# A change to a kernel

A Trainium2 kernel in raw Bass. Each change is traced through the code before it is run; then its result is given, and at the end why.

## The inputs

From the reference program:

~~~python
kernel_name = 'mk_lm_tower_d1_tok_ids2048_r4_0e961c'
~~~

The reference program's inputs, by name, type and shape:

~~~text
x: int32 [2, 1024]
L0_tok_emb_table: float32 [128, 512]
L0_tok_norm_weight: float32 [512]
L0_tok_proj_weight: float32 [512, 512]
L0_attn_wq: float32 [512, 512]
L0_attn_wk: float32 [512, 128]
L0_attn_wv: float32 [512, 128]
L0_attn_wo: float32 [512, 512]
L0_ffn_w_gate: float32 [2048, 512]
L0_ffn_w_up: float32 [2048, 512]
L0_ffn_w_down: float32 [512, 2048]
~~~

## The kernel

This version passes the check below. Parts that the changes do not touch are left out, as marked.

~~~python
import concourse.bass as bass
from concourse import mybir
from contextlib import ExitStack
ALU = mybir.AluOpType
ACT = mybir.ActivationFunctionType
AX = mybir.AxisListType
F32 = mybir.dt.float32
F16 = mybir.dt.float16
BF16 = mybir.dt.bfloat16
I32 = mybir.dt.int32
ABSMAX = bass.bass_isa.ReduceOp.max
P = 128
B, SEQ, VOCAB, D = 2, 1024, 128, 512
HEADS, KV, HD = 32, 8, 16
HID = 2048
TOK = B * SEQ
DC = D // P
HC = HID // P
TILES = TOK // P
BLK = 256
TPB = BLK // P
BLOCKS = TOK // BLK
REP = HEADS // KV
GT = KV
GB = GT * TPB
GW = REP * VOCAB
PVW = 2 * HD + 1
SLOTS = HC + 4 * TPB
H0_SLOT, Y_SLOT, YT_SLOT, WO_SLOT, DEV_SLOT, NORM_SLOT, XN_SLOT = (9, 18), (11, 19), (13, 20), (14, 21), (15, 22), (16, 22), (17, 23)
PIECES = [(w, c, p) for w in range(3) for p in ("scale", "split") for c in range(4)]
RING = 3
EPS_RMS, EPS_LN = 1e-6, 1e-5
NEG = -3.0e38
X_UP = 2.0 ** 11
C_UP = 32.0
TINY = 1e-30
U_MAX, U_RED, U_SPLIT, D_BOUND, D_RED = [0, 1, 2, 3], 4, [5, 6, 7, 8], [9, 10, 11, 12], 14
RSQRT_MAGIC = float(0x5F3759DF - (1 << 22) - (1 << 31))
NEWTON = 3
LN_STEPS = 3 + 2 + 2 * NEWTON
def lm_block(nc, x_row, x_col, emb, nw, projT, wq, wk, wv, wo, wgT, wuT, wdT, out):
    ctx = ExitStack()
    with ctx:
        def sb(name, width, dt):
            return ctx.enter_context(nc.sbuf_tensor(name, [P, width], dt))
        def sem(name):
            return ctx.enter_context(nc.semaphore(name))
# ... lines 48 to 57 left out
        Wo = sb("wo_split", 2 * DC * D, F16)
# ... lines 59 to 61 left out
        Va3 = Va[:, :].rearrange("p (g c) -> p g c", g=KV)
        OT = sb("onehot_T", TOK, F16)
        Cn = sb("counts", TILES * VOCAB, F16)
        Pen = sb("unseen_penalty", TILES * VOCAB, BF16)
        xT = sb("xn_T_split", 2 * DC * BLK, F16)
        xTh, xTl = (xT[:, i * DC * BLK:(i + 1) * DC * BLK].rearrange("p (c n) -> p c n", c=DC) for i in (0, 1))
        T = [sb(f"weights{i}", GW, F32) for i in range(4)]
# ... lines 69 to 76 left out
        xn = sb("xn", D, F32)
        th = [sb(f"tanh{i}", BLK, F32) for i in range(2)]
        ffn = sb("ffn_results", 2 * D + 4 * BLK, F32)
# ... lines 80 to 84 left out
        ident = sb("ident", P, F32)
        st = sb("ln_stats", 16, F32)
        sc = sb("scales", 48, F32)
        pm = sb("part_max", 40, F32)
        u32 = Us[:, :].bitcast(F32)
        d32 = Ds[:, :].bitcast(F32)
        t_KE = u32[:, 0:4096].rearrange("p (m h v) -> p m h v", m=4, h=8)
        t_proj = u32[:, 4096:6144].rearrange("p (k n) -> p k n", k=DC)
        t_wq = u32[:, 6144:8192].rearrange("p (k n) -> p k n", k=DC)
        t_wo = d32[:, 0:2048]
        t_abs = PVs[0][:, 0:1024].bitcast(F16)
        t_emb, t_en, t_sq, t_h0, t_xt = (d32[:, 2048 + 512 * i:2560 + 512 * i] for i in range(5))
        t_eT = d32[:, 4608:5120].rearrange("p (k u) -> p k u", k=DC)
        t_xtT = d32[:, 5120:5632].rearrange("p (k u) -> p k u", k=DC)
        t_qT = d32[:, 5632:6144].rearrange("p (k u) -> p k u", k=DC)
        t_wk = d32[:, 6144:6656].rearrange("p (k n) -> p k n", k=DC)
        t_wv = d32[:, 6656:7168].rearrange("p (k n) -> p k n", k=DC)
        t_wkr = T[0], T[1], T[2], T[3]
        t_on = Gs[:, 0:2048].bitcast(BF16)
        t_xb = Gs[:, 2048:6144].bitcast(I32)
        g32 = Gs[:, 6144:].bitcast(F32)
        t_iota_r, t_iota_c, t_xc, t_nw, t_mask = (g32[:, 0:128], g32[:, 128:129], g32[:, 132:148],
                                                  g32[:, 148:152], g32[:, 152:160])
        t_xci = g32[:, 160:176].bitcast(I32)
        t_tri, t_ones = (g32[:, 192 + 64 * i:256 + 64 * i].bitcast(BF16) for i in (0, 1))
        stage = [gated[:, 0:4096].bitcast(F32), gated[:, 4096:8192].bitcast(F32), ffn[:, 0:HID]]
        bank = [ctx.enter_context(nc.psum_tensor(f"bank{i}", [P, 512], F32)) for i in range(8)]
        b_S, b_tail, b_WT, b_PV = bank[:4]
        b_ffn = bank[4:]
        x_in, emb_in, proj_in, qkv_in, wo_in = (sem(n) for n in ("x_in", "emb_in", "proj_in", "qkv_in", "wo_in"))
        stage_in = [sem(f"stage{i}_in") for i in range(RING)]
        stage_used = [sem(f"stage{i}_used") for i in range(RING)]
        consts = sem("consts")
        passed = sem("waits_passed")
        cstep = sem("const_step")
        vstep, astep = sem("vector_step"), sem("scalar_step")
        onehot = sem("onehot")
        cnt_up = sem("counts_scaled")
        cnt_mm, cnt_ev = sem("counts_mm"), sem("counts_evacuated")
        tab = {n: sem("tab_" + n) for n in ("ssq1", "en", "eT_mm", "eT", "proj", "ssq2", "h0", "h0hi", "xt", "xtT_mm", "xtT",
                                            "wkr", "q_mm", "k_mm", "v_mm", "q", "ke", "s_mm", "maxes", "reduced",
                                            "vwo", "scaled", "hi", "lo", "vone", "fmax")}
        split_hi, split_lo = ([sem(f"{w}_{half}") for w in ("gate", "up", "down")] for half in ("hi", "lo"))
        red = [sem(f"{w}_reduced") for w in ("gate", "up", "down")]
        bound = [sem(f"{w}_bound") for w in ("gate", "up", "down")]
        scaled = [sem(f"{w}_scaled") for w in ("gate", "up", "down")]
# ... lines 131 to 144 left out
        POW = dict(S=0, V=1, wo=2, g=3, u=4, d=5)
        def pw(n):
            return sc[:, POW[n]:POW[n] + 1]
        def col(i):
            return sc[:, i:i + 1]
        s_S, s_V, s_wo, s_g, s_u, s_d = (col(8 + i) for i in range(6))
        c_exp, c_nexp, c_vo, c_tanh, c_out, c_tmp = (col(16 + i) for i in range(6))
        def grp(ap):
            return ap.rearrange("p (h v) -> p h v", h=REP)
        def piece_src(i):
            w, c, _ = PIECES[i]
            if w < 2:
                return (wgT, wuT)[w][c * P:(c + 1) * P, :]
            return wdT.rearrange("(j p) n -> p j n", p=P)[:, 4 * c:4 * c + 4, :]
        def piece_dst(i, half):
            w, c, _ = PIECES[i]
            at = half * DC * HID + c * HID
            return (Gs, Us, Ds)[w][:, at:at + HID]
        def wait_apart(eng, signal, value):
            eng.wait_ge(signal, value)
            eng.sem_inc(passed, 1)
        def arrived(eng, i):
            eng.wait_ge(stage_in[i % RING], 16 * (i // RING + 1))
        def piece(w, purpose, c):
            return PIECES.index((w, c, purpose))
        block = ctx.enter_context(nc.Block())
        @block.sync
        def _(sp):
            sp.sem_inc(fin_rdy, TPB)
            for k in range(TPB):
                sp.sem_inc(stored[k], 16)
            sp.dma_start(t_xci, x_col).then_inc(x_in, 16)
            sp.dma_start(t_xb, x_row.partition_broadcast(P)).then_inc(x_in, 16)
            sp.dma_start(t_emb, emb).then_inc(emb_in, 16)
            sp.dma_start(t_nw, nw).then_inc(emb_in, 16)
            sp.dma_start(t_proj, projT.rearrange("(k p) n -> p k n", p=P)).then_inc(proj_in, 16)
            sp.dma_start(t_wk, wk.rearrange("(k p) n -> p k n", p=P)).then_inc(qkv_in, 16)
            sp.dma_start(t_wq, wq.rearrange("(k p) n -> p k n", p=P)).then_inc(qkv_in, 16)
            sp.dma_start(t_wv, wv.rearrange("(k p) n -> p k n", p=P)).then_inc(qkv_in, 16)
            sp.dma_start(t_wo.rearrange("p (k n) -> p k n", k=DC),
                         wo.rearrange("(k p) n -> p k n", p=P)).then_inc(wo_in, 16)
            for i, (w, _, _) in enumerate(PIECES):
                if i >= RING:
                    sp.wait_ge(stage_used[i % RING], i // RING)
                dst = stage[i % RING]
                if w == 2:
                    dst = dst.rearrange("p (j n) -> p j n", j=4)
                sp.dma_start(dst, piece_src(i)).then_inc(stage_in[i % RING], 16)
            with sp.Fori(0, BLOCKS) as m:
                for k in range(TPB):
                    sp.wait_ge(fin_rdy, m * TPB + TPB + k + 1)
                    sp.dma_start(out[bass.ds(m * BLK + k * P, P), :], outs[k][:, :]).then_inc(stored[k], 16)
            for k in range(TPB):
                sp.wait_ge(stored[k], 16 * BLOCKS + 16)
        @block.gpsimd
        def _(pool):
# ... lines 201 to 222 left out
                                     .broadcast_to([P, KV, REP, HD]))
            last.then_inc(tab["wkr"], 1)
            pool.wait_ge(tab["maxes"], 1)
            g.partition_all_reduce(pm[:, 16:20], pm[:, 0:4], P, ABSMAX).then_inc(tab["reduced"], 1)
            def reduce_bound(w):
                pool.wait_ge(bound[w], 4 if w == 2 else 1)
                if w == 2:
                    g.partition_all_reduce(pm[:, 24:28], pm[:, 4:8], P, ABSMAX).then_inc(red[w], 1)
                else:
                    g.partition_all_reduce(pm[:, 20:21], pm[:, 12:13], P, ABSMAX).then_inc(red[w], 1)
            def prep(s):
                if s == U_RED:
                    reduce_bound(1)
                if s == D_RED:
                    reduce_bound(2)
            def slots(n, att, ffn, m):
                if ffn:
                    pool.wait_ge(fin_rdy, m * TPB + TPB)
                    wait_apart(pool, h1_rdy, m * TPB + TPB)
                    g.tensor_copy(h1c[0][:, :], h1n[0][:, :])
                    g.tensor_copy(h1c[1][:, :], h1n[1][:, :]).then_inc(h1_cp, 1)
                for s in range(SLOTS):
                    if att and s < GB:
                        k = s // GT
                        wait_apart(pool, exp_done, n * GB + s + 1)
                        w = grp(T[s % 4][:, :])
                        cs = Cn[:, bass.ds(n * BLK + k * P, P)].unsqueeze(1).broadcast_to([P, REP, VOCAB])
                        g.tensor_tensor(w, w, cs, ALU.mult).then_inc(w_rdy, 1)
                    if ffn and 1 <= s <= HC:
                        j = s - 1
                        pool.wait_ge(gt_hi, m * HC + j + 1)
                        g.tensor_tensor(gtl[:, j, :], g2[j % 2][:, :], gth[:, j, :], ALU.subtract).then_inc(gt_lo, 1)
                    for k in range(TPB):
                        if att and s == Y_SLOT[k]:
                            pool.wait_ge(pv_ev, n * GB + GT * k + GT)
                            if not isinstance(n, int) or n * TPB + k > 0:
                                pool.wait_ge(yt_rdy, n * TPB + k)
                            pv = PVs[k][:, :].rearrange("p (h c) -> p h c", h=HEADS)
                            yv = y[:, :].rearrange("p (h d) -> p h d", h=HEADS)
                            g.tensor_tensor(yv, pv[:, :, 0:HD], pv[:, :, HD:2 * HD], ALU.add).then_inc(num_rdy, 1)
                            pool.wait_ge(num_rdy, n * TPB + k + 1)
                            pool.wait_ge(rd_rdy, n * TPB + k + 1)
                            g.tensor_tensor(yv, yv, rden[k][:, :].unsqueeze(2).broadcast_to([P, HEADS, HD]),
                                            ALU.mult).then_inc(y_rdy, 1)
                    if not ffn:
                        prep(s)
# ... lines 269 to 273 left out
        def _(act):
            a = nc.scalar
            act.wait_ge(emb_in, 32)
            a.activation(t_sq, t_emb, ACT.Square, accum_out=st[:, 0:1]).then_inc(tab["ssq1"], 1)
            for i in range(4):
                act.wait_ge(cnt_mm, i + 1)
                a.activation(Cn[:, i * 512:(i + 1) * 512], bank[i][:, :], ACT.Copy, scale=C_UP).then_inc(cnt_up, 1)
            act.wait_ge(tab["proj"], 1)
            act.wait_ge(tab["ssq1"], 1)
            a.activation(t_sq, bank[5][:, :], ACT.Square, accum_out=st[:, 1:2]).then_inc(tab["ssq2"], 1)
            act.wait_ge(tab["h0"], 1)
            a.activation(H0[:, 0:D], t_h0, ACT.Copy, scale=X_UP).then_inc(tab["h0hi"], 1)
            act.wait_ge(wo_in, 16)
            a.activation(t_abs, t_wo, ACT.Abs,
                         accum_out=pm[:, 2:3]).then_inc(tab["fmax"], 1)
            act.wait_ge(tab["xtT_mm"], 1)
            a.activation(t_xtT.rearrange("p k u -> p (k u)"), bank[4][:, :], ACT.Copy).then_inc(tab["xtT"], 1)
            act.wait_ge(tab["q_mm"], 1)
            a.activation(t_qT.rearrange("p k u -> p (k u)"), bank[6][:, :], ACT.Copy).then_inc(tab["q"], 1)
            act.wait_ge(tab["scaled"], 1)
            for i in range(8):
                a.activation(Sh[:, i * 512:(i + 1) * 512], bank[i][:, :], ACT.Copy, scale=s_S).then_inc(tab["hi"], 1)
            vs = xn[:, 0:P].rearrange("p (g d) -> p g d", g=KV)
            a.activation(Va3[:, :, 0:HD], vs, ACT.Copy, scale=s_V).then_inc(tab["hi"], 1)
            a.activation(Wo[:, 0:DC * D], t_wo, ACT.Copy, scale=s_wo).then_inc(tab["hi"], 1)
            def split_high(w, c):
                i = piece(w, "split", c)
                arrived(act, i)
                if c == 0 and w:
                    act.wait_ge(scaled[w], 1)
                a.activation(piece_dst(i, 0), stage[i % RING], ACT.Copy,
                             scale=(s_g, s_u, s_d)[w]).then_inc(split_hi[w], 1)
            def prep(s):
                if s in U_SPLIT:
                    split_high(1, U_SPLIT.index(s))
                if s in D_BOUND:
                    c = D_BOUND.index(s)
                    i = piece(2, "scale", c)
                    arrived(act, i)
                    a.activation(stage[i % RING], stage[i % RING], ACT.Abs,
                                 accum_out=pm[:, 4 + c:5 + c]).then_inc(bound[2], 1)
                    act.wait_ge(bound[2], c + 1)
                    act.sem_inc(stage_used[i % RING], 1)
            for c in range(4):
                split_high(0, c)
            def slots(n, att, ffn, m):
                for s in range(SLOTS):
                    if ffn and 1 <= s <= HC:
                        j = s - 1
                        act.wait_ge(gu_rdy, m * HC + j + 1)
                        if j > 1:
                            act.wait_ge(a_rdy, m * HC + j - 1)
                        a.activation(th[j % 2][:, :], b_ffn[j % 4][:, 0:BLK], ACT.Tanh, scale=c_tanh).then_inc(th_rdy, 1)
                    if att and 2 <= s < GB + 2:
                        q = s - 2
                        act.wait_ge(wt_rdy, n * GB + q + 1)
                        if not isinstance(n, int) or n * GB + q - 1 > 0:
                            act.wait_ge(pv_rdy, n * GB + q - 1)
                        a.activation(WTh[q % 2][:, :], b_WT[:, :], ACT.Copy).then_inc(wt_hi, 1)
                    if att and s < GB:
                        act.wait_ge(bias_rdy, n * GB + s + 1)
                        for h in range(REP):
                            t = T[s % 4][:, h * VOCAB:(h + 1) * VOCAB]
                            last = a.activation(t, t, ACT.Exp, bias=nm[s % 4][:, h:h + 1], scale=c_exp)
                        last.then_inc(exp_done, 1)
                    if att and 3 <= s < GB + 3:
                        k, hg = divmod(s - 3, GT)
                        act.wait_ge(pv_rdy, n * GB + s - 2)
                        if hg == 0 and (not isinstance(n, int) or n * TPB + k - 1 > 0):
                            act.wait_ge(y_rdy, n * TPB + k - 1)
                        w = REP * PVW
                        a.activation(PVs[k][:, hg * w:(hg + 1) * w], b_PV[:, 0:w], ACT.Copy).then_inc(pv_ev, 1)
                    if ffn and 1 <= s <= HC:
                        j = s - 1
                        act.wait_ge(g2_rdy, m * HC + j + 1)
                        a.activation(gth[:, j, :], g2[j % 2][:, :], ACT.Copy).then_inc(gt_hi, 1)
                    for k in range(TPB):
                        if att and s == H0_SLOT[k]:
                            act.wait_ge(h0_rdy, n * TPB + k + 1)
                            if not isinstance(n, int) or n * TPB + k > 0:
                                act.wait_ge(h1_rdy, n * TPB + k)
                            a.activation(h0s[:, :], b_tail[:, :], ACT.Copy, scale=1.0 / X_UP).then_inc(h0_ev, 1)
                        if att and s == YT_SLOT[k]:
                            act.wait_ge(yt_rdy, n * TPB + k + 1)
                            if not isinstance(n, int) or n * TPB + k > 0:
                                act.wait_ge(wo_rdy, n * TPB + k)
                            a.activation(yT[:, 0:D], b_tail[:, :], ACT.Copy).then_inc(yt_hi, 1)
                        if att and s == XN_SLOT[k]:
                            act.wait_ge(xt_rdy, n * TPB + k + 1)
                            if ffn:
                                act.wait_ge(gu_rdy, m * HC + HC)
                            a.activation(xTh[:, :, k * P:(k + 1) * P],
                                         b_tail[:, :].rearrange("p (c n) -> p c n", c=DC),
                                         ACT.Copy, scale=X_UP).then_inc(xt_hi, 1)
                    if not ffn:
                        prep(s)
# ... lines 370 to 376 left out
        def _(dve):
            v = nc.vector
            steps = [0]
            def link(ins):
                steps[0] += 1
                ins.then_inc(vstep, 1)
                dve.wait_ge(vstep, steps[0])
            def rsqrt(half, y0, tmp, chain):
                chain(v.tensor_scalar(tmp.bitcast(I32), half.bitcast(I32), 1, None, ALU.logical_shift_right))
                chain(v.tensor_scalar(y0.bitcast(I32), tmp.bitcast(I32), -1.0, RSQRT_MAGIC, ALU.mult, ALU.add))
                for _ in range(NEWTON):
                    chain(v.scalar_tensor_tensor(tmp, y0, y0, half, ALU.mult, ALU.mult))
                    chain(v.scalar_tensor_tensor(y0, tmp, 1.5, y0, ALU.subtract, ALU.mult))
            dve.wait_ge(x_in, 32)
            dve.wait_ge(consts, 1)
            link(v.tensor_copy(t_xc, t_xci))
            v.tensor_tensor(t_on.rearrange("p (t u) -> p t u", t=TILES),
                            t_iota_r.unsqueeze(1).broadcast_to([P, TILES, VOCAB]),
                            t_xc.unsqueeze(2).broadcast_to([P, TILES, VOCAB]), ALU.is_equal).then_inc(onehot, 1)
            v.tensor_scalar(OT[:, :], t_xb, t_iota_c, None, ALU.is_equal).then_inc(onehot, 1)
            dve.wait_ge(tab["ssq1"], 1)
            link(v.tensor_scalar(st[:, 2:3], st[:, 0:1], 0.5 / D, 0.5 * EPS_RMS, ALU.mult, ALU.add))
            rsqrt(st[:, 2:3], st[:, 3:4], st[:, 13:14], link)
            v.tensor_scalar(t_en, t_emb, st[:, 3:4], None, ALU.mult).then_inc(tab["en"], 1)
            dve.wait_ge(tab["eT_mm"], 1)
            v.tensor_tensor(t_eT, bank[4][:, :].rearrange("p (k u) -> p k u", k=DC),
                            t_nw.unsqueeze(2).broadcast_to([P, DC, VOCAB]), ALU.mult).then_inc(tab["eT"], 1)
            for i in range(4):
                dve.wait_ge(cnt_up, i + 1)
                v.tensor_scalar(Pen[:, i * 512:(i + 1) * 512], bank[i][:, :], 0.0, NEG, ALU.is_equal,
                                ALU.mult).then_inc(cnt_ev, 1)
            dve.wait_ge(tab["ssq2"], 1)
            link(v.tensor_scalar(st[:, 2:3], st[:, 1:2], 0.5 / D, 0.5 * EPS_RMS, ALU.mult, ALU.add))
            rsqrt(st[:, 2:3], st[:, 3:4], st[:, 13:14], link)
# ... lines 411 to 414 left out
            link(v.tensor_scalar(st[:, 2:3], st[:, 11:12], 0.5, 0.5 * EPS_LN, ALU.mult, ALU.add))
            rsqrt(st[:, 2:3], st[:, 12:13], st[:, 13:14], link)
            v.tensor_scalar(t_xt, t_h0, st[:, 10:11], st[:, 12:13], ALU.subtract, ALU.mult).then_inc(tab["xt"], 1)
            dve.wait_ge(tab["h0hi"], 1)
            v.scalar_tensor_tensor(H0[:, D:2 * D], t_h0, X_UP, H0[:, 0:D], ALU.mult,
                                   ALU.subtract).then_inc(tab["lo"], 1)
            def largest(w, c):
                i = piece(w, "scale", c)
                arrived(dve, i)
                v.tensor_reduce(pm[:, 8 + c:9 + c] if w else sc[:, 36 + c:37 + c], stage[i % RING], AX.X, ALU.max,
                                apply_absolute_value=True).then_inc(stage_used[i % RING], 1)
            for c in range(3):
                largest(0, c)
            dve.wait_ge(tab["k_mm"], 1)
            for m in range(DC):
                last = v.tensor_tensor(t_KE[:, m, :, :],
                                       bank[7][:, m * P:(m + 1) * P].unsqueeze(1).broadcast_to([P, 8, VOCAB]),
                                       t_mask.unsqueeze(2).broadcast_to([P, 8, VOCAB]), ALU.mult)
            last.then_inc(tab["ke"], 1)
            dve.wait_ge(tab["v_mm"], 1)
            v.tensor_copy(xn[:, 0:P], bank[5][:, 0:P]).then_inc(tab["vwo"], 1)
            dve.wait_ge(tab["vwo"], 1)
            v.tensor_reduce(pm[:, 1:2], xn[:, 0:P], AX.X, ALU.max, apply_absolute_value=True)
            largest(0, 3)
            dve.wait_ge(stage_used[piece(0, "scale", 3) % RING], piece(0, "scale", 3) // RING + 1)
            v.tensor_reduce(pm[:, 3:4], sc[:, 36:40], AX.X, ALU.max)
            for i in range(8):
                dve.wait_ge(tab["s_mm"], i + 1)
                last = v.tensor_reduce(pm[:, 28 + i:29 + i], bank[i][:, :], AX.X, ALU.max, apply_absolute_value=True)
            link(last)
            dve.wait_ge(tab["fmax"], 1)
            v.tensor_reduce(pm[:, 0:1], pm[:, 28:36], AX.X, ALU.max).then_inc(tab["maxes"], 1)
            def powers(at, n, done):
                link(v.tensor_scalar(sc[:, 24 + at:24 + at + n], pm[:, 16 + at:16 + at + n], TINY, None, ALU.max))
                link(v.tensor_scalar(sc[:, at:at + n].bitcast(I32), sc[:, 24 + at:24 + at + n].bitcast(I32),
                                     0x7F800000, None, ALU.bitwise_and))
                link(v.reciprocal(sc[:, 32 + at:32 + at + n], sc[:, at:at + n]))
                link(v.tensor_scalar(sc[:, 8 + at:8 + at + n], sc[:, 32 + at:32 + at + n], 2.0 ** 14, None, ALU.mult))
            dve.wait_ge(tab["reduced"], 1)
            powers(0, 4, None)
            v.tensor_scalar(c_tanh, pw("g"), 2.0 ** -26, None, ALU.mult)
            v.tensor_scalar(c_exp, pw("S"), 2.0 ** -14 * HD ** -0.5, None, ALU.mult)
            v.tensor_scalar(c_nexp, pw("S"), -(2.0 ** -14) * HD ** -0.5, None, ALU.mult)
            v.tensor_scalar(c_vo, pw("V"), pw("wo"), 2.0 ** -28, ALU.mult, ALU.mult).then_inc(tab["scaled"], 1)
# ... lines 459 to 462 left out
                                       Sh[:, i * 512:(i + 1) * 512], ALU.mult, ALU.subtract)
            dve.wait_ge(tab["hi"], 9)
            v.scalar_tensor_tensor(Va3[:, :, HD:2 * HD], xn[:, 0:P].rearrange("p (g d) -> p g d", g=KV), s_V,
                                   Va3[:, :, 0:HD], ALU.mult, ALU.subtract)
            dve.wait_ge(tab["hi"], 10)
            v.scalar_tensor_tensor(Wo[:, DC * D:2 * DC * D], t_wo, s_wo, Wo[:, 0:DC * D], ALU.mult,
                                   ALU.subtract).then_inc(tab["lo"], 1)
            def split_low(w, c):
                i = piece(w, "split", c)
                dve.wait_ge(split_hi[w], c + 1)
                v.scalar_tensor_tensor(piece_dst(i, 1), stage[i % RING], (s_g, s_u, s_d)[w], piece_dst(i, 0),
                                       ALU.mult, ALU.subtract).then_inc(stage_used[i % RING], 1)
            def prep(s):
                if s in U_MAX:
                    largest(1, U_MAX.index(s))
                if s == U_MAX[-1]:
                    i = piece(1, "scale", 3)
                    dve.wait_ge(stage_used[i % RING], i // RING + 1)
                    v.tensor_reduce(pm[:, 12:13], pm[:, 8:12], AX.X, ALU.max).then_inc(bound[1], 1)
                if s == U_RED:
                    dve.wait_ge(red[1], 1)
                    powers(4, 1, None)
                    v.tensor_scalar(c_tmp, pw("g"), pw("u"), None, ALU.mult).then_inc(scaled[1], 1)
                if s in U_SPLIT:
                    split_low(1, U_SPLIT.index(s))
                if s == D_RED:
                    dve.wait_ge(red[2], 1)
                    link(v.tensor_reduce(pm[:, 21:22], pm[:, 24:28], AX.X, ALU.max))
                    powers(5, 1, None)
                    v.tensor_scalar(c_out, c_tmp, pw("d"), 2.0 ** -9, ALU.mult, ALU.mult).then_inc(scaled[2], 1)
            for c in range(4):
                split_low(0, c)
            def slots(n, att, ffn, m):
                done = [0] * TPB
                for s in range(SLOTS):
# ... lines 498 to 526 left out
                        def ln_link(ins, k=k):
                            done[k] += 1
                            ins.then_inc(lnstep, 1)
                            dve.wait_ge(lnstep, (n * TPB + k) * LN_STEPS + done[k])
# ... lines 531 to 584 left out
        def _(pe):
            t = nc.tensor
            on = t_on.rearrange("p (t u) -> p t u", t=TILES)
            pe.wait_ge(onehot, 1)
            per = SEQ // P
            for tl in range(TILES):
                first = tl // per * per
# ... lines 592 to 594 left out
                    last = t.matmul(o, t_ones, on[:, e, :], start=False, stop=e == tl - 1)
                if tl % 4 == 3:
                    last.then_inc(cnt_mm, 1)
            pe.wait_ge(tab["en"], 1)
            for k in range(DC):
                last = t.transpose(bank[4][:, k * P:(k + 1) * P], t_en[:, k * P:(k + 1) * P], ident[:, :])
            last.then_inc(tab["eT_mm"], 1)
            pe.wait_ge(tab["eT"], 1)
            pe.wait_ge(proj_in, 16)
            for k in range(DC):
                last = t.matmul(bank[5][:, :], t_eT[:, k, :], t_proj[:, k, :], start=k == 0, stop=k == DC - 1)
            last.then_inc(tab["proj"], 1)
            pe.wait_ge(tab["xt"], 1)
            for k in range(DC):
                last = t.transpose(bank[4][:, k * P:(k + 1) * P], t_xt[:, k * P:(k + 1) * P], ident[:, :])
            last.then_inc(tab["xtT_mm"], 1)
            pe.wait_ge(tab["xtT"], 1)
            pe.wait_ge(tab["wkr"], 1)
            for m in range(DC):
                for k in range(DC):
                    last = t.matmul(bank[7][:, m * P:(m + 1) * P], t_wkr[k][:, m * P:(m + 1) * P], t_xtT[:, k, :],
                                    start=k == 0, stop=k == DC - 1)
            last.then_inc(tab["k_mm"], 1)
            for m in range(DC):
                for k in range(DC):
                    last = t.matmul(bank[6][:, m * P:(m + 1) * P], t_wq[:, k, m * P:(m + 1) * P], t_xtT[:, k, :],
                                    start=k == 0, stop=k == DC - 1)
            last.then_inc(tab["q_mm"], 1)
            for k in range(DC):
                last = t.matmul(bank[5][:, 0:P], t_xtT[:, k, :], t_wv[:, k, :], start=k == 0, stop=k == DC - 1)
            last.then_inc(tab["v_mm"], 1)
            pe.wait_ge(cnt_ev, 4)
            pe.wait_ge(tab["q"], 1)
            pe.wait_ge(tab["ke"], 1)
            pe.wait_ge(tab["vwo"], 1)
            for i in range(8):
                m, half = divmod(i, 2)
                t.matmul(bank[i][:, :], t_qT[:, m, :], t_KE[:, m, 4 * half:4 * half + 4, :],
                         start=True, stop=True).then_inc(tab["s_mm"], 1)
            pe.wait_ge(tab["lo"], 2)
            pe.wait_ge(tab["vone"], 1)
            pe.wait_ge(onehot, 2)
            def slots(n, att, ffn, m):
                for s in range(SLOTS):
# ... lines 639 to 664 left out
                    for k in range(TPB):
# ... lines 666 to 677 left out
                                last = t.transpose(b_tail[:, c * P:(c + 1) * P], y[:, c * P:(c + 1) * P], ident[:, :])
                            last.then_inc(yt_rdy, 1)
                        if att and s == WO_SLOT[k]:
                            pe.wait_ge(yt_lo, tl + 1)
                            for c in range(DC):
                                yh, yl = (yT[:, i * D + c * P:i * D + (c + 1) * P] for i in (0, 1))
                                t.matmul(b_tail[:, :], yh, Woh[:, c, :], start=c == 0, stop=False)
# ... lines 685 to 733 left out
def kernel(**inputs):
# ... lines 735 to 754 left out
    for name, a in lay.items():
        a = np.ascontiguousarray(a)
        arrays[f"in_{name}"] = a
        args.append(nc.dram_tensor(f"in_{name}", a.shape, mybir.dt.from_np(a.dtype), kind="ExternalInput").ap())
    args.append(nc.dram_tensor("out_rows_dram", (TOK, D), F32, kind="ExternalOutput").ap())
# ... lines 760 to 763 left out
~~~

## The check

Each version is built for the chip and then run in the instruction-level simulator with its race detector on. The run must end, and the outputs must be finite and agree with the reference within bounds. A version can fail by a data race, a semaphore race, a deadlock, NaN or inf, wrong values, a read of memory that it has not written, or a refusal by the build. The simulator fills memory that was never written with NaN and refuses most reads of bytes that still belong to an earlier tile.

## Change 1, to the kernel above

~~~diff
--- before.py
+++ after.py
@@ -27,14 +27,15 @@
 PVW = 2 * HD + 1
 SLOTS = HC + 4 * TPB
 H0_SLOT, Y_SLOT, YT_SLOT, WO_SLOT, DEV_SLOT, NORM_SLOT, XN_SLOT = (9, 18), (11, 19), (13, 20), (14, 21), (15, 22), (16, 22), (17, 23)
-PIECES = [(w, c, p) for w in range(3) for p in ("scale", "split") for c in range(4)]
+PIECES = [(w, c, p) for p in ("scale", "split") for w in range(3) for c in range(4)]
 RING = 3
 EPS_RMS, EPS_LN = 1e-6, 1e-5
 NEG = -3.0e38
 X_UP = 2.0 ** 11
 C_UP = 32.0
 TINY = 1e-30
-U_MAX, U_RED, U_SPLIT, D_BOUND, D_RED = [0, 1, 2, 3], 4, [5, 6, 7, 8], [9, 10, 11, 12], 14
+G_MAX, G_RED, U_MAX, U_RED, D_BOUND, D_RED = [0, 1, 2, 3], 4, [4, 5, 6, 7], 8, [8, 9, 10, 11], 13
+G_SPLIT, U_SPLIT, WO_SPLIT = [12, 14, 16, 17], [18, 19, 20, 21], 10
 RSQRT_MAGIC = float(0x5F3759DF - (1 << 22) - (1 << 31))
 NEWTON = 3
 LN_STEPS = 3 + 2 + 2 * NEWTON
@@ -111,7 +112,7 @@
         bank = [ctx.enter_context(nc.psum_tensor(f"bank{i}", [P, 512], F32)) for i in range(8)]
         b_S, b_tail, b_WT, b_PV = bank[:4]
         b_ffn = bank[4:]
-        x_in, emb_in, proj_in, qkv_in, wo_in = (sem(n) for n in ("x_in", "emb_in", "proj_in", "qkv_in", "wo_in"))
+        x_in, xb_in, emb_in, proj_in, qkv_in, wo_in = (sem(n) for n in ("x_in", "xb_in", "emb_in", "proj_in", "qkv_in", "wo_in"))
         stage_in = [sem(f"stage{i}_in") for i in range(RING)]
         stage_used = [sem(f"stage{i}_used") for i in range(RING)]
         consts = sem("consts")
@@ -120,6 +121,7 @@
         vstep, astep = sem("vector_step"), sem("scalar_step")
         onehot = sem("onehot")
         cnt_up = sem("counts_scaled")
+        wo_hi, wo_lo = sem("wo_hi"), sem("wo_lo")
         cnt_mm, cnt_ev = sem("counts_mm"), sem("counts_evacuated")
         tab = {n: sem("tab_" + n) for n in ("ssq1", "en", "eT_mm", "eT", "proj", "ssq2", "h0", "h0hi", "xt", "xtT_mm", "xtT",
                                             "wkr", "q_mm", "k_mm", "v_mm", "q", "ke", "s_mm", "maxes", "reduced",
@@ -174,13 +176,13 @@
             for k in range(TPB):
                 sp.sem_inc(stored[k], 16)
             sp.dma_start(t_xci, x_col).then_inc(x_in, 16)
-            sp.dma_start(t_xb, x_row.partition_broadcast(P)).then_inc(x_in, 16)
             sp.dma_start(t_emb, emb).then_inc(emb_in, 16)
             sp.dma_start(t_nw, nw).then_inc(emb_in, 16)
             sp.dma_start(t_proj, projT.rearrange("(k p) n -> p k n", p=P)).then_inc(proj_in, 16)
             sp.dma_start(t_wk, wk.rearrange("(k p) n -> p k n", p=P)).then_inc(qkv_in, 16)
             sp.dma_start(t_wq, wq.rearrange("(k p) n -> p k n", p=P)).then_inc(qkv_in, 16)
             sp.dma_start(t_wv, wv.rearrange("(k p) n -> p k n", p=P)).then_inc(qkv_in, 16)
+            sp.dma_start(t_xb, x_row.partition_broadcast(P)).then_inc(xb_in, 16)
             sp.dma_start(t_wo.rearrange("p (k n) -> p k n", k=DC),
                          wo.rearrange("(k p) n -> p k n", p=P)).then_inc(wo_in, 16)
             for i, (w, _, _) in enumerate(PIECES):
@@ -223,14 +225,16 @@
                                      .broadcast_to([P, KV, REP, HD]))
             last.then_inc(tab["wkr"], 1)
             pool.wait_ge(tab["maxes"], 1)
-            g.partition_all_reduce(pm[:, 16:20], pm[:, 0:4], P, ABSMAX).then_inc(tab["reduced"], 1)
+            g.partition_all_reduce(pm[:, 16:19], pm[:, 0:3], P, ABSMAX).then_inc(tab["reduced"], 1)
             def reduce_bound(w):
                 pool.wait_ge(bound[w], 4 if w == 2 else 1)
                 if w == 2:
                     g.partition_all_reduce(pm[:, 24:28], pm[:, 4:8], P, ABSMAX).then_inc(red[w], 1)
                 else:
-                    g.partition_all_reduce(pm[:, 20:21], pm[:, 12:13], P, ABSMAX).then_inc(red[w], 1)
+                    g.partition_all_reduce(pm[:, 19 + w:20 + w], pm[:, 12 + w:13 + w], P, ABSMAX).then_inc(red[w], 1)
             def prep(s):
+                if s == G_RED:
+                    reduce_bound(0)
                 if s == U_RED:
                     reduce_bound(1)
                 if s == D_RED:
@@ -275,37 +279,41 @@
             a = nc.scalar
             act.wait_ge(emb_in, 32)
             a.activation(t_sq, t_emb, ACT.Square, accum_out=st[:, 0:1]).then_inc(tab["ssq1"], 1)
-            for i in range(4):
-                act.wait_ge(cnt_mm, i + 1)
-                a.activation(Cn[:, i * 512:(i + 1) * 512], bank[i][:, :], ACT.Copy, scale=C_UP).then_inc(cnt_up, 1)
             act.wait_ge(tab["proj"], 1)
             act.wait_ge(tab["ssq1"], 1)
             a.activation(t_sq, bank[5][:, :], ACT.Square, accum_out=st[:, 1:2]).then_inc(tab["ssq2"], 1)
             act.wait_ge(tab["h0"], 1)
             a.activation(H0[:, 0:D], t_h0, ACT.Copy, scale=X_UP).then_inc(tab["h0hi"], 1)
-            act.wait_ge(wo_in, 16)
-            a.activation(t_abs, t_wo, ACT.Abs,
-                         accum_out=pm[:, 2:3]).then_inc(tab["fmax"], 1)
             act.wait_ge(tab["xtT_mm"], 1)
             a.activation(t_xtT.rearrange("p k u -> p (k u)"), bank[4][:, :], ACT.Copy).then_inc(tab["xtT"], 1)
-            act.wait_ge(tab["q_mm"], 1)
-            a.activation(t_qT.rearrange("p k u -> p (k u)"), bank[6][:, :], ACT.Copy).then_inc(tab["q"], 1)
+            for i in range(4):
+                act.wait_ge(cnt_mm, i + 1)
+                a.activation(Cn[:, i * 512:(i + 1) * 512], bank[i][:, :], ACT.Copy, scale=C_UP).then_inc(cnt_up, 1)
+            act.wait_ge(tab["v_mm"], 1)
+            a.activation(xn[:, 0:P], bank[5][:, 0:P], ACT.Copy).then_inc(tab["vwo"], 1)
+            for m in range(DC):
+                act.wait_ge(tab["q_mm"], m + 1)
+                a.activation(t_qT[:, m, :], bank[6][:, m * P:(m + 1) * P], ACT.Copy).then_inc(tab["q"], 1)
+            act.wait_ge(wo_in, 16)
+            a.activation(t_abs, t_wo, ACT.Abs, accum_out=pm[:, 2:3]).then_inc(tab["fmax"], 1)
             act.wait_ge(tab["scaled"], 1)
             for i in range(8):
                 a.activation(Sh[:, i * 512:(i + 1) * 512], bank[i][:, :], ACT.Copy, scale=s_S).then_inc(tab["hi"], 1)
             vs = xn[:, 0:P].rearrange("p (g d) -> p g d", g=KV)
             a.activation(Va3[:, :, 0:HD], vs, ACT.Copy, scale=s_V).then_inc(tab["hi"], 1)
-            a.activation(Wo[:, 0:DC * D], t_wo, ACT.Copy, scale=s_wo).then_inc(tab["hi"], 1)
             def split_high(w, c):
                 i = piece(w, "split", c)
                 arrived(act, i)
-                if c == 0 and w:
+                if c == 0:
                     act.wait_ge(scaled[w], 1)
                 a.activation(piece_dst(i, 0), stage[i % RING], ACT.Copy,
                              scale=(s_g, s_u, s_d)[w]).then_inc(split_hi[w], 1)
             def prep(s):
-                if s in U_SPLIT:
-                    split_high(1, U_SPLIT.index(s))
+                if s == WO_SPLIT - 1:
+                    a.activation(Wo[:, 0:DC * D], t_wo, ACT.Copy, scale=s_wo).then_inc(wo_hi, 1)
+                for w, at in ((0, G_SPLIT), (1, U_SPLIT)):
+                    if s + 1 in at:
+                        split_high(w, at.index(s + 1))
                 if s in D_BOUND:
                     c = D_BOUND.index(s)
                     i = piece(2, "scale", c)
@@ -314,8 +322,6 @@
                                  accum_out=pm[:, 4 + c:5 + c]).then_inc(bound[2], 1)
                     act.wait_ge(bound[2], c + 1)
                     act.sem_inc(stage_used[i % RING], 1)
-            for c in range(4):
-                split_high(0, c)
             def slots(n, att, ffn, m):
                 for s in range(SLOTS):
                     if ffn and 1 <= s <= HC:
@@ -387,13 +393,12 @@
                 for _ in range(NEWTON):
                     chain(v.scalar_tensor_tensor(tmp, y0, y0, half, ALU.mult, ALU.mult))
                     chain(v.scalar_tensor_tensor(y0, tmp, 1.5, y0, ALU.subtract, ALU.mult))
-            dve.wait_ge(x_in, 32)
+            dve.wait_ge(x_in, 16)
             dve.wait_ge(consts, 1)
             link(v.tensor_copy(t_xc, t_xci))
             v.tensor_tensor(t_on.rearrange("p (t u) -> p t u", t=TILES),
                             t_iota_r.unsqueeze(1).broadcast_to([P, TILES, VOCAB]),
                             t_xc.unsqueeze(2).broadcast_to([P, TILES, VOCAB]), ALU.is_equal).then_inc(onehot, 1)
-            v.tensor_scalar(OT[:, :], t_xb, t_iota_c, None, ALU.is_equal).then_inc(onehot, 1)
             dve.wait_ge(tab["ssq1"], 1)
             link(v.tensor_scalar(st[:, 2:3], st[:, 0:1], 0.5 / D, 0.5 * EPS_RMS, ALU.mult, ALU.add))
             rsqrt(st[:, 2:3], st[:, 3:4], st[:, 13:14], link)
@@ -401,10 +406,6 @@
             dve.wait_ge(tab["eT_mm"], 1)
             v.tensor_tensor(t_eT, bank[4][:, :].rearrange("p (k u) -> p k u", k=DC),
                             t_nw.unsqueeze(2).broadcast_to([P, DC, VOCAB]), ALU.mult).then_inc(tab["eT"], 1)
-            for i in range(4):
-                dve.wait_ge(cnt_up, i + 1)
-                v.tensor_scalar(Pen[:, i * 512:(i + 1) * 512], bank[i][:, :], 0.0, NEG, ALU.is_equal,
-                                ALU.mult).then_inc(cnt_ev, 1)
             dve.wait_ge(tab["ssq2"], 1)
             link(v.tensor_scalar(st[:, 2:3], st[:, 1:2], 0.5 / D, 0.5 * EPS_RMS, ALU.mult, ALU.add))
             rsqrt(st[:, 2:3], st[:, 3:4], st[:, 13:14], link)
@@ -415,44 +416,46 @@
             link(v.tensor_scalar(st[:, 2:3], st[:, 11:12], 0.5, 0.5 * EPS_LN, ALU.mult, ALU.add))
             rsqrt(st[:, 2:3], st[:, 12:13], st[:, 13:14], link)
             v.tensor_scalar(t_xt, t_h0, st[:, 10:11], st[:, 12:13], ALU.subtract, ALU.mult).then_inc(tab["xt"], 1)
+            dve.wait_ge(xb_in, 16)
+            v.tensor_scalar(OT[:, :], t_xb, t_iota_c, None, ALU.is_equal).then_inc(onehot, 1)
             dve.wait_ge(tab["h0hi"], 1)
             v.scalar_tensor_tensor(H0[:, D:2 * D], t_h0, X_UP, H0[:, 0:D], ALU.mult,
                                    ALU.subtract).then_inc(tab["lo"], 1)
             def largest(w, c):
                 i = piece(w, "scale", c)
                 arrived(dve, i)
-                v.tensor_reduce(pm[:, 8 + c:9 + c] if w else sc[:, 36 + c:37 + c], stage[i % RING], AX.X, ALU.max,
+                v.tensor_reduce(pm[:, 8 + c:9 + c], stage[i % RING], AX.X, ALU.max,
                                 apply_absolute_value=True).then_inc(stage_used[i % RING], 1)
-            for c in range(3):
-                largest(0, c)
-            dve.wait_ge(tab["k_mm"], 1)
+            def seen(i):
+                dve.wait_ge(cnt_up, i + 1)
+                v.tensor_scalar(Pen[:, i * 512:(i + 1) * 512], bank[i][:, :], 0.0, NEG, ALU.is_equal,
+                                ALU.mult).then_inc(cnt_ev, 1)
+            def score_max(i):
+                dve.wait_ge(tab["s_mm"], i + 1)
+                return v.tensor_reduce(pm[:, 28 + i:29 + i], bank[i][:, :], AX.X, ALU.max, apply_absolute_value=True)
             for m in range(DC):
-                last = v.tensor_tensor(t_KE[:, m, :, :],
-                                       bank[7][:, m * P:(m + 1) * P].unsqueeze(1).broadcast_to([P, 8, VOCAB]),
-                                       t_mask.unsqueeze(2).broadcast_to([P, 8, VOCAB]), ALU.mult)
-            last.then_inc(tab["ke"], 1)
-            dve.wait_ge(tab["v_mm"], 1)
-            v.tensor_copy(xn[:, 0:P], bank[5][:, 0:P]).then_inc(tab["vwo"], 1)
+                dve.wait_ge(tab["k_mm"], m + 1)
+                v.tensor_tensor(t_KE[:, m, :, :],
+                                bank[7][:, m * P:(m + 1) * P].unsqueeze(1).broadcast_to([P, 8, VOCAB]),
+                                t_mask.unsqueeze(2).broadcast_to([P, 8, VOCAB]), ALU.mult).then_inc(tab["ke"], 1)
+                for i in (2 * m, 2 * m + 1):
+                    if m < 2:
+                        seen(i)
             dve.wait_ge(tab["vwo"], 1)
             v.tensor_reduce(pm[:, 1:2], xn[:, 0:P], AX.X, ALU.max, apply_absolute_value=True)
-            largest(0, 3)
-            dve.wait_ge(stage_used[piece(0, "scale", 3) % RING], piece(0, "scale", 3) // RING + 1)
-            v.tensor_reduce(pm[:, 3:4], sc[:, 36:40], AX.X, ALU.max)
             for i in range(8):
-                dve.wait_ge(tab["s_mm"], i + 1)
-                last = v.tensor_reduce(pm[:, 28 + i:29 + i], bank[i][:, :], AX.X, ALU.max, apply_absolute_value=True)
+                last = score_max(i)
             link(last)
             dve.wait_ge(tab["fmax"], 1)
             v.tensor_reduce(pm[:, 0:1], pm[:, 28:36], AX.X, ALU.max).then_inc(tab["maxes"], 1)
-            def powers(at, n, done):
+            def powers(at, n):
                 link(v.tensor_scalar(sc[:, 24 + at:24 + at + n], pm[:, 16 + at:16 + at + n], TINY, None, ALU.max))
                 link(v.tensor_scalar(sc[:, at:at + n].bitcast(I32), sc[:, 24 + at:24 + at + n].bitcast(I32),
                                      0x7F800000, None, ALU.bitwise_and))
                 link(v.reciprocal(sc[:, 32 + at:32 + at + n], sc[:, at:at + n]))
                 link(v.tensor_scalar(sc[:, 8 + at:8 + at + n], sc[:, 32 + at:32 + at + n], 2.0 ** 14, None, ALU.mult))
             dve.wait_ge(tab["reduced"], 1)
-            powers(0, 4, None)
-            v.tensor_scalar(c_tanh, pw("g"), 2.0 ** -26, None, ALU.mult)
+            powers(0, 3)
             v.tensor_scalar(c_exp, pw("S"), 2.0 ** -14 * HD ** -0.5, None, ALU.mult)
             v.tensor_scalar(c_nexp, pw("S"), -(2.0 ** -14) * HD ** -0.5, None, ALU.mult)
             v.tensor_scalar(c_vo, pw("V"), pw("wo"), 2.0 ** -28, ALU.mult, ALU.mult).then_inc(tab["scaled"], 1)
@@ -463,35 +466,40 @@
                                        Sh[:, i * 512:(i + 1) * 512], ALU.mult, ALU.subtract)
             dve.wait_ge(tab["hi"], 9)
             v.scalar_tensor_tensor(Va3[:, :, HD:2 * HD], xn[:, 0:P].rearrange("p (g d) -> p g d", g=KV), s_V,
-                                   Va3[:, :, 0:HD], ALU.mult, ALU.subtract)
-            dve.wait_ge(tab["hi"], 10)
-            v.scalar_tensor_tensor(Wo[:, DC * D:2 * DC * D], t_wo, s_wo, Wo[:, 0:DC * D], ALU.mult,
-                                   ALU.subtract).then_inc(tab["lo"], 1)
+                                   Va3[:, :, 0:HD], ALU.mult, ALU.subtract).then_inc(tab["lo"], 1)
             def split_low(w, c):
                 i = piece(w, "split", c)
                 dve.wait_ge(split_hi[w], c + 1)
                 v.scalar_tensor_tensor(piece_dst(i, 1), stage[i % RING], (s_g, s_u, s_d)[w], piece_dst(i, 0),
                                        ALU.mult, ALU.subtract).then_inc(stage_used[i % RING], 1)
             def prep(s):
-                if s in U_MAX:
-                    largest(1, U_MAX.index(s))
-                if s == U_MAX[-1]:
-                    i = piece(1, "scale", 3)
-                    dve.wait_ge(stage_used[i % RING], i // RING + 1)
-                    v.tensor_reduce(pm[:, 12:13], pm[:, 8:12], AX.X, ALU.max).then_inc(bound[1], 1)
+                if s == G_RED:
+                    dve.wait_ge(red[0], 1)
+                    powers(3, 1)
+                    v.tensor_scalar(c_tanh, pw("g"), 2.0 ** -26, None, ALU.mult).then_inc(scaled[0], 1)
+                for w, at in ((0, G_MAX), (1, U_MAX)):
+                    if s in at:
+                        largest(w, at.index(s))
+                    if s == at[-1]:
+                        i = piece(w, "scale", 3)
+                        dve.wait_ge(stage_used[i % RING], i // RING + 1)
+                        v.tensor_reduce(pm[:, 12 + w:13 + w], pm[:, 8:12], AX.X, ALU.max).then_inc(bound[w], 1)
                 if s == U_RED:
                     dve.wait_ge(red[1], 1)
-                    powers(4, 1, None)
+                    powers(4, 1)
                     v.tensor_scalar(c_tmp, pw("g"), pw("u"), None, ALU.mult).then_inc(scaled[1], 1)
-                if s in U_SPLIT:
-                    split_low(1, U_SPLIT.index(s))
+                if s == WO_SPLIT:
+                    dve.wait_ge(wo_hi, 1)
+                    v.scalar_tensor_tensor(Wo[:, DC * D:2 * DC * D], t_wo, s_wo, Wo[:, 0:DC * D], ALU.mult,
+                                           ALU.subtract).then_inc(wo_lo, 1)
+                for w, at in ((0, G_SPLIT), (1, U_SPLIT)):
+                    if s in at:
+                        split_low(w, at.index(s))
                 if s == D_RED:
                     dve.wait_ge(red[2], 1)
                     link(v.tensor_reduce(pm[:, 21:22], pm[:, 24:28], AX.X, ALU.max))
-                    powers(5, 1, None)
+                    powers(5, 1)
                     v.tensor_scalar(c_out, c_tmp, pw("d"), 2.0 ** -9, ALU.mult, ALU.mult).then_inc(scaled[2], 1)
-            for c in range(4):
-                split_low(0, c)
             def slots(n, att, ffn, m):
                 done = [0] * TPB
                 for s in range(SLOTS):
@@ -585,6 +593,15 @@
         def _(pe):
             t = nc.tensor
             on = t_on.rearrange("p (t u) -> p t u", t=TILES)
+            pe.wait_ge(tab["en"], 1)
+            for k in range(DC):
+                last = t.transpose(bank[4][:, k * P:(k + 1) * P], t_en[:, k * P:(k + 1) * P], ident[:, :])
+            last.then_inc(tab["eT_mm"], 1)
+            pe.wait_ge(tab["eT"], 1)
+            pe.wait_ge(proj_in, 16)
+            for k in range(DC):
+                last = t.matmul(bank[5][:, :], t_eT[:, k, :], t_proj[:, k, :], start=k == 0, stop=k == DC - 1)
+            last.then_inc(tab["proj"], 1)
             pe.wait_ge(onehot, 1)
             per = SEQ // P
             for tl in range(TILES):
@@ -595,42 +612,37 @@
                     last = t.matmul(o, t_ones, on[:, e, :], start=False, stop=e == tl - 1)
                 if tl % 4 == 3:
                     last.then_inc(cnt_mm, 1)
-            pe.wait_ge(tab["en"], 1)
-            for k in range(DC):
-                last = t.transpose(bank[4][:, k * P:(k + 1) * P], t_en[:, k * P:(k + 1) * P], ident[:, :])
-            last.then_inc(tab["eT_mm"], 1)
-            pe.wait_ge(tab["eT"], 1)
-            pe.wait_ge(proj_in, 16)
-            for k in range(DC):
-                last = t.matmul(bank[5][:, :], t_eT[:, k, :], t_proj[:, k, :], start=k == 0, stop=k == DC - 1)
-            last.then_inc(tab["proj"], 1)
             pe.wait_ge(tab["xt"], 1)
             for k in range(DC):
                 last = t.transpose(bank[4][:, k * P:(k + 1) * P], t_xt[:, k * P:(k + 1) * P], ident[:, :])
             last.then_inc(tab["xtT_mm"], 1)
             pe.wait_ge(tab["xtT"], 1)
             pe.wait_ge(tab["wkr"], 1)
+            for k in range(DC):
+                last = t.matmul(bank[5][:, 0:P], t_xtT[:, k, :], t_wv[:, k, :], start=k == 0, stop=k == DC - 1)
+            last.then_inc(tab["v_mm"], 1)
+            def vocabulary_scores(m):
+                pe.wait_ge(tab["ke"], DC if m == DC - 1 else m + 1)
+                pe.wait_ge(tab["q"], DC if m == DC - 1 else m + 1)
+                if m < 2:
+                    pe.wait_ge(cnt_ev, 2 * m + 2)
+                if m == 2:
+                    pe.wait_ge(tab["vwo"], 1)
+                for half in (0, 1):
+                    t.matmul(bank[2 * m + half][:, :], t_qT[:, m, :], t_KE[:, m, 4 * half:4 * half + 4, :],
+                             start=True, stop=True).then_inc(tab["s_mm"], 1)
             for m in range(DC):
                 for k in range(DC):
                     last = t.matmul(bank[7][:, m * P:(m + 1) * P], t_wkr[k][:, m * P:(m + 1) * P], t_xtT[:, k, :],
                                     start=k == 0, stop=k == DC - 1)
-            last.then_inc(tab["k_mm"], 1)
-            for m in range(DC):
+                last.then_inc(tab["k_mm"], 1)
                 for k in range(DC):
                     last = t.matmul(bank[6][:, m * P:(m + 1) * P], t_wq[:, k, m * P:(m + 1) * P], t_xtT[:, k, :],
                                     start=k == 0, stop=k == DC - 1)
-            last.then_inc(tab["q_mm"], 1)
-            for k in range(DC):
-                last = t.matmul(bank[5][:, 0:P], t_xtT[:, k, :], t_wv[:, k, :], start=k == 0, stop=k == DC - 1)
-            last.then_inc(tab["v_mm"], 1)
-            pe.wait_ge(cnt_ev, 4)
-            pe.wait_ge(tab["q"], 1)
-            pe.wait_ge(tab["ke"], 1)
-            pe.wait_ge(tab["vwo"], 1)
-            for i in range(8):
-                m, half = divmod(i, 2)
-                t.matmul(bank[i][:, :], t_qT[:, m, :], t_KE[:, m, 4 * half:4 * half + 4, :],
-                         start=True, stop=True).then_inc(tab["s_mm"], 1)
+                last.then_inc(tab["q_mm"], 1)
+                if m >= 1:
+                    vocabulary_scores(m - 1)
+            vocabulary_scores(DC - 1)
             pe.wait_ge(tab["lo"], 2)
             pe.wait_ge(tab["vone"], 1)
             pe.wait_ge(onehot, 2)
@@ -678,6 +690,8 @@
                                 last = t.transpose(b_tail[:, c * P:(c + 1) * P], y[:, c * P:(c + 1) * P], ident[:, :])
                             last.then_inc(yt_rdy, 1)
                         if att and s == WO_SLOT[k]:
+                            if not ffn and k == 0:
+                                pe.wait_ge(wo_lo, 1)
                             pe.wait_ge(yt_lo, tl + 1)
                             for c in range(DC):
                                 yh, yl = (yT[:, i * D + c * P:i * D + (c + 1) * P] for i in (0, 1))
~~~

### Trace

1. The hunks, in order.
- `PIECES`: all "scale" pieces first (indices 0–11), then "split" (12–23); ring slot is `i % 3`.
- Slot constants: new `G_MAX`, `G_RED`, `G_SPLIT`, `WO_SPLIT`; U and D slots move.
- New semaphores `xb_in`, `wo_hi`, `wo_lo`.
- SP: the `t_xb` load moves later and signals `xb_in`.
- Pool: first reduce shrinks to `pm[:, 0:3]` → `pm[:, 16:19]`; `reduce_bound(w)` reads `pm[:, 12+w]`, writes `pm[:, 19+w]`.
- ACT: `Cn` copies (banks 0–3) move later; `xn` copy out of bank 5 moves here; `t_qT` copied per column block of bank 6; the `Wo` high half and gate splits move into `prep`.
- DVE: `OT` moves behind `xb_in`; `t_KE` built per block of bank 7 after `k_mm >= m+1`; `Pen` becomes `seen(i)`; gate scales and the `Wo` low half move into `prep`.
- PE: projection first; V matmul earlier; K, Q and score matmuls interleaved per m; a `wo_lo` wait.

2. Input semaphores. `x_in` now has one DMA and a wait for 16; `xb_in` has one DMA and `dve.wait_ge(xb_in, 16)` ahead of the `OT` instruction. `onehot` still reaches 2, from DVE in the same order. `t_xb` lies in `Gs[:, 2048:6144]`, and the first gate split into `Gs` comes in slot 11, behind `scaled[0]`, a later DVE increment. Closed.

3. Bank 5. ACT reads it in `a.activation(t_sq, bank[5][:, :], ACT.Square, ...)` with `ssq2`. PE's V matmul overwrites `bank[5][:, 0:P]` after `pe.wait_ge(tab["xtT"], 1)`, which follows `xt`, which follows DVE's wait for `ssq2`. DVE's own read of bank 5 for `t_h0` sits in lines left out, ahead of `xt`. The score matmul into bank 5 (m=2, half 1) follows `pe.wait_ge(tab["vwo"], 1)`. Ordered.

4. Banks 0–3. Counts are written by PE (`cnt_mm`), read by ACT (`cnt_up`), then by DVE in `seen(i)` after `cnt_up >= i+1` (`cnt_ev`). `vocabulary_scores(0)` writes banks 0 and 1 after `cnt_ev >= 2`; `vocabulary_scores(1)` writes banks 2 and 3 after `cnt_ev >= 4`. DVE runs `seen(0)`, `seen(1)` at m=0 and `seen(2)`, `seen(3)` at m=1, so the counts match. Is there a cycle? ACT needs `cnt_mm`, which PE gives before `xt`; `q` needs `v_mm` and `q_mm`, given before any score wait. No cycle here.

5. Bank 7, the loop by hand. PE at m=0 writes `bank[7][:, 0:128]`, raises `k_mm` to 1, writes `bank[6][:, 0:128]`, raises `q_mm` to 1. `if m >= 1` is false, so no wait follows. At m=1 PE goes straight to
`t.matmul(bank[7][:, m * P:(m + 1) * P], t_wkr[k][...], t_xtT[:, k, :], start=k == 0, ...)`
on columns 128–255, all 128 partitions.
DVE at m=0 passes `dve.wait_ge(tab["k_mm"], m + 1)` at value 1 and reads `bank[7][:, 0:128]` for `t_KE[:, 0]`, 8 × 128 elements per partition.
Does anything order PE's m=1 write against that read? PE's first wait on `tab["ke"]` is inside `vocabulary_scores(0)`, which is called after the m=1 K and Q matmuls. DVE waited only for `k_mm >= 1`. Neither side waits for the other. `bank[7]` is `[P, 512]` F32, one 2 KiB bank, and both accesses cover all four quadrants.

6. Do disjoint columns make this legal? The Trainium skill, in "PSUM — Partial Sum Buffer", states that two engines on one bank and 32-partition quadrant at once raise a collision error even when their columns are disjoint, that the hardware does not arbitrate, and that PSUM must be guarded by bank and quadrant rather than by address. The version before had one `k_mm` increment after all four blocks, so DVE read bank 7 only after every write. That order is gone: a TensorE write and a VectorE read of bank 7 are unordered. This is a PSUM bank conflict.

7. The later trips. At m=2 PE writes `bank[7][:, 256:384]` after only `ke >= 1`, while DVE reads `bank[7][:, 128:256]` once `k_mm >= 2`. At m=3 PE has waited for `ke >= 2` and writes columns 384–511 while DVE may read 256–383. The conflict repeats on each trip.

8. Bank 6 has the same shape. ACT: `act.wait_ge(tab["q_mm"], m + 1)` then reads `bank[6][:, m * P:(m + 1) * P]`. PE writes block 1 of bank 6 with no wait on `tab["q"]` before it; `q >= 1` is waited for only in `vocabulary_scores(0)`, afterwards. ACT's read of block 0 and PE's write of block 1 are unordered, a second conflict. The last call, `vocabulary_scores(3)`, overwrites banks 6 and 7 after `ke >= 4` and `q >= 4`; that part is ordered.

9. `tab["lo"]` and `tab["hi"]`. `lo` gets one increment from the `H0` low half and one from `Va3`, meeting `pe.wait_ge(tab["lo"], 2)`. `hi` ends at 9 and the wait for 10 is removed. Consistent.

10. The stage ring in the first `slots` call. Gate scale pieces 0–3 are consumed in slots 0–3, up 4–7 in slots 4–7, down 8–11 by ACT in slots 8–11. Gate split pieces 12–15: high in slots 11, 13, 15, 16, low in 12, 14, 16, 17. Piece 15 shares slot 0 with piece 12 and needs `stage_used[0] >= 5`, given in slot 12. Up pieces 16–19: high in 17–20, low in 18–21; piece 16 needs piece 13 freed (slot 14). The increments arrive in index order per ring slot. The down splits are in lines left out.

11. `pm` reuse. `largest(1, 0)` in slot 4 rewrites `pm[:, 8]` after `dve.wait_ge(red[0], 1)`, which follows `bound[0]` on the reduce that read `pm[:, 8:12]`. That reduce waits only for the piece-3 increment; the linkage to the three earlier reduces is DVE queue order, completed in FIFO. `powers(3, 1)` reads `pm[:, 19]`, written by `reduce_bound(0)`; `powers(4, 1)` reads `pm[:, 20]`. Indices agree.

12. Aliases. `t_wo = d32[:, 0:2048]` is read in slots 9 and 10; `Ds` is overwritten only by down splits, which need pieces 20–23 and so come later. `t_abs` aliases `PVs[0]`; its write precedes `fmax`, long before slot 3. `t_on`, `t_mask` in `Gs` are last read before `scaled[0]`. `wo_lo` rises in slot 10 and PE waits for it in slot 14. The rest of `slots` is left out.

13. Weighing. The semaphore counts add up and no cycle appears in the printed lines. The missing order on banks 7 and 6 exists on every schedule, lies in the prologue, and is met before any slot work. The data columns are disjoint, so values could be right if the detector went by address only; by the bank rule the first failure should be DVE's read of `bank[7][:, 0:128]` against PE's m=1 write, or the equivalent on bank 6. The forecast is a data race of the PSUM bank-conflict kind.

Verdict before the run: it fails with a data race (chance of passing: 10 in 100).

### Result

The version failed with a data race.

~~~text
PsumBankConflict: PSUM bank conflict (core 0): DVE READ(bank7) and the earlier PE WRITE(bank7) both use PSUM bank 7, partitions 0-31, and nothing orders them: the earlier instruction is PE instruction #100 and engine DVE is only synchronized with PE instructions through #92.
Prior Instruction I-2258 :  PE Matmult out=[dt.float32@bank7_set+128:[[512, 128], [1, 128]]] in=[dt.float32@down_split_set+5504:[[8192, 128], [1, 128]], dt.float32@weights3_set+128:[[512, 128], [1, 128]]] start_tensor_calc=False stop_tensor_calc=True tile_size=(128, 128) tile_position=(0, 0)  update:S[tab_k_mm]++1
Current Instruction I-1220 : DVE TensorTensor wait:S[tab_k_mm]>=1 out=[dt.float32@up_split_set:[[8192, 128], [1, 1024]]] in=[dt.float32@bank7_set:[[512, 128], [0, 8], [1, 128]], dt.float32@gate_split_set+3224:[[8192, 128], [1, 8], [0, 128]]] op=AluOpType.mult  update:S[tab_ke]++1
~~~

## Trying a fix

Steps 5, 7 and 8 found this. PE #100 is the last m=1 K matmul, columns 128-255, unordered with DVE's ke read of bank 7; its k_mm>=1 covers PE only through #92. Writes to banks 7 and 6 need waits for ke and q respectively.

~~~diff
--- before.py
+++ after.py
@@ -633,8 +633,12 @@
                              start=True, stop=True).then_inc(tab["s_mm"], 1)
             for m in range(DC):
+                if m:
+                    pe.wait_ge(tab["ke"], m)
                 for k in range(DC):
                     last = t.matmul(bank[7][:, m * P:(m + 1) * P], t_wkr[k][:, m * P:(m + 1) * P], t_xtT[:, k, :],
                                     start=k == 0, stop=k == DC - 1)
                 last.then_inc(tab["k_mm"], 1)
+                if m:
+                    pe.wait_ge(tab["q"], m)
                 for k in range(DC):
                     last = t.matmul(bank[6][:, m * P:(m + 1) * P], t_wq[:, k, m * P:(m + 1) * P], t_xtT[:, k, :],
~~~

Before block m, PE now waits until m reads of bank 7 and m reads of bank 6 are complete; the k_mm and q_mm waits order the other direction. No cycle appears: those reads need only earlier blocks, and seen(i) needs counts issued before xt. The per-block interleaving stays. The remaining risk is a second fault in the moved preparation or in left-out lines, which the early conflict may have hidden. Chance of passing: 82 in 100.

The patched version passed the check.

The run confirms that the program as patched is free of detected faults and its outputs agree; it was not run on a chip. The patch cures the fault on both banks. It gives up the overlap of PE's next block in a bank with the reader of the block before there; Q writes can still overlap DVE's K reads, and K writes ACT's Q reads. No run tested the wait on `q` alone, so its need rests on the code.

## Why change 1 failed

The rule is in the Trainium skill, "PSUM — Partial Sum Buffer": two engines on one bank and quadrant collide even on disjoint columns, giving an error status and mostly wrong reads. A chip would be harmed whenever the accesses overlap (not run). Before the change, the single increments of `k_mm` and `q_mm`, each after all four blocks, protected these reads.

The trace in hindsight. The forecast was right. Steps 5 and 6 decided it and step 13 named the reported pair. Two side remarks are false, and neither touches the verdict. Step 4 says `q_mm` is given before any score wait, but only its first two increments are; the third follows the waits of `vocabulary_scores(0)` and the fourth those of `vocabulary_scores(1)`. There is still no cycle, since each wait on `q` needs only increments of `q_mm` already given. Step 11 says the reduce waits only for the piece-3 increment, but for the gate `stage_used[0] >= 2` counts pieces 0 and 3, so only pieces 1 and 2 rest on queue order. The result settles the doubt in step 13: for two engines in PSUM the detector goes by bank and quadrant, not by address. The conflicts of steps 7 and 8 follow from the code but were not reported, as the run stopped first. Steps 3, 10 and 12 rested on left-out lines. Step 11 took DVE queue order as completion order for the earlier reduces without citing a skill page; the patched version leaves those lines alone and passes, which settles it for the simulator only.

To carry over. When a change turns one semaphore increment after a matmul loop into one per column block of a PSUM bank, check that PE's write of the next block goes to another bank or to other quadrants, or is ordered against the reader of the previous block: the write waits for that read, or the read waits for that write; disjoint columns in one bank and quadrant do not separate them.
